# A change to a kernel

A Trainium2 kernel in raw Bass. Each change is traced through the code before it is run; then its result is given, and at the end why.

## The inputs

From the reference program:

~~~python
kernel_name = 'mk_flamingo_gated_d1_seqx_r4_26d503'
~~~

The reference program's inputs, by name, type and shape:

~~~text
x: float32 [4, 512, 512]
ctx_1024: float32 [4, 512, 256]
g_xattn: float32 [1]
g_ffn: float32 [1]
L0_xattn_in_proj_w: float32 [512, 256]
L0_xattn_conv_w: float32 [512, 4]
L0_xattn_conv_b: float32 [512]
L0_xattn_x_proj_w: float32 [48, 512]
L0_xattn_dt_proj_w: float32 [512, 16]
L0_xattn_dt_proj_b: float32 [512]
L0_xattn_A_log: float32 [512, 16]
L0_xattn_D: float32 [512]
L0_ffn_gate_weight: float32 [64, 512]
L0_ffn_inv_mapping: int32 [8, 8]
L0_ffn_mask_up_W: float32 [8, 512, 8]
L0_ffn_gate_W: float32 [8, 352, 512]
L0_ffn_gate_qa: float32 [8, 8, 8, 512]
L0_ffn_gate_qb: float32 [8, 8, 352, 8]
L0_ffn_gate_scale: float32 [8, 352]
L0_ffn_up_W: float32 [8, 352, 512]
L0_ffn_up_qa: float32 [8, 8, 8, 512]
L0_ffn_up_qb: float32 [8, 8, 352, 8]
L0_ffn_up_scale: float32 [8, 352]
L0_ffn_down_W: float32 [8, 512, 352]
L0_ffn_down_qa: float32 [8, 8, 8, 352]
L0_ffn_down_qb: float32 [8, 8, 512, 8]
L0_ffn_down_scale: float32 [8, 512]
L0_ffn_sh_gate_W: float32 [704, 512]
L0_ffn_sh_up_W: float32 [704, 512]
L0_ffn_sh_down_W: float32 [512, 704]
~~~

## The kernel

This version passes the check below. Parts that the changes do not touch are left out, as marked.

~~~python
from contextlib import ExitStack
import concourse.bass as bass
from concourse import mybir
F32 = mybir.dt.float32
F32R = mybir.dt.float32r
I32 = mybir.dt.int32
ALU = mybir.AluOpType
ACT = mybir.ActivationFunctionType
AX_X = mybir.AxisListType.X
P = 128
B, L, H = 4, 512, 512
HC = H // P
# ... lines 13 to 15 left out
NF, NK, NR = 8, 8, 8
# ... lines 17 to 19 left out
I = 352
IC = 3
IW = [min(P, I - P * m) for m in range(IC)]
NX = NF + 2
EPS = 1e-5
HALF = P // 2
GU = 2 * HC * I
D_W, D_QA, D_QB, D_S = 0, IC * H, IC * H + IC * P, IC * H + IC * P + H
D_SPLIT, D_ALL = D_S, D_S + H
PRE_IN, PRE_XP, PRE_DT, PRE_ALL = 0, 2 * H, 3 * H, 4 * H
R_QA, R_QB, R_S = 0, HC * P, HC * P + I
R_MU, R_SEL = R_S + I, R_S + I + H
# ... lines 32 to 34 left out
def gated_ssm_moe(nc, x, ctxT, gu, dd, pre, rr, cst, inv, out):
    with ExitStack() as ctx:
        def sb(name, shape, dt=F32):
            return ctx.enter_context(nc.sbuf_tensor(name, shape, dt))
        def sem(name):
            return ctx.enter_context(nc.semaphore(name))
        def dram(name, shape):
            return nc.dram_tensor(name, shape, F32, kind="Internal").ap()
        NB = NX * B
# ... lines 44 to 62 stand in the diff
        ws_d = dram("ws_d", [NE, NR, L])
        bc_d = dram("bc_d", [B, NS, 2, L])
        cs = sb("cs", [P, C_ALL])
        inv_i = sb("inv_i", [NE, NE], I32)
        pm = sb("pm", [NE, NE])
        a_neg = sb("a_neg", [P, HC * NS])
        cwh, cbh = sb("cwh", [P, HC * TAPS]), sb("cbh", [P, HC])
        gwx = sb("gwx", [P, HC, 3 * NE], F32R)
        sel2 = sb("sel2", [P, NE])
        mr1, mlo = sb("mr1", [P, 1]), sb("mlo", [P, 1])
        gw = cs[:, C_GW:C_GW + HC * NE].rearrange("p (c n) -> p c n", c=HC)
        tgx, tgf = sb("tgx", [P, 1]), sb("tgf", [P, 1])
        xx = [sb("xx%d" % k, [P, LC, H]) for k in range(2)]
        xnb = sb("xnb", [P, 2, HC, L], F32R)
        xn_h, xn_l = xnb[:, 0], xnb[:, 1]
        wr, ws = sb("wr", [P, 2, L]), sb("ws", [P, 2, L], F32R)
        aw, dawf = sb("aw", [P, L]), sb("dawf", [P, L])
        inv_f = dawf[0:NE, 0:NE]
        awp = sb("awp", [P, 2, L], F32R)
        aw_h, aw_l = awp[:, 0], awp[:, 1]
        rnd, daw_s = sb("rnd", [P, L], F32R), sb("daw_s", [P, L], F32R)
        tt = sb("tt", [P, 2, L])
        muT = tt[:].rearrange("p a l -> p (a l)")[:, 0:HC * 3 * HALF].rearrange("p (c n) -> p c n", c=HC)
        hhl = sb("hhl", [P, 2, IC, L], F32R)
        hh, hl = hhl[:, 0], hhl[:, 1]
        delta, du = sb("delta", [P, HC, L]), sb("du", [P, HC, L])[:]
        yx = sb("yx", [P, HC, L + TAPS - 1])
        y = yx[:, :, TAPS - 1:]
        z = sb("z", [P, HC, L])[:]
        zt = dawf
        NREP, NRING = 3, 4
        rep = sb("rep", [P, NREP, 2, L])[:]
        ring = sb("ring", [P, NRING, L])[:]
        bst, mv = sb("bst", [P, LC, 6]), sb("mv", [P, LC, 2])
        st = sb("st", [P, 8, LC])
        mx = sb("mx", [P, LC])
        sc = sb("sc", [P, LC, NE + 2])
        m8 = sb("m8", [P, LC, 8])
        g1, g2 = sb("g1", [P, LC * NF]), sb("g2", [P, LC * NF])
        scal = sb("scal", [P, LC, NF])
        lgT = aw
        rp = z[:, 0, 0:LC * (NE + 2)].rearrange("p (c n) -> p c n", c=LC)
        wd = z[:, 1, 0:LC * NE].rearrange("p (c n) -> p c n", c=LC)
        flat = ring[:, 2, 0:LC * NE].rearrange("p (g k) -> p g k", k=NK)
        fz = ring[:, 2, LC * NE:2 * LC * NE].rearrange("p (g k) -> p g k", k=NK)
        soft2 = wr[:, 1].rearrange("p (c a n) -> p c a n", c=LC, a=2)
        wdT = ring[0:NE, 2]
# ... lines 110 to 117 stand in the diff
        bcs = zt[0:HALF, :]
        w_e = [z[:, 0:2], z[:, 2:4]]
        half = [slice(0, 2), slice(2, 4)]
        def u_of(nb):
            return xx[1] if nb == 0 else xx[nb % 2]
# ... lines 123 to 126 left out
        raw_0 = [
            ("gm0", 1, rflat[:, 0:1024], -1, -1, -1, -1), ("gm1", 1, rflat[:, 1024:2048], -1, -1, -1, -1),
            ("gm2", 1, rflat[:, 2048:2816], -1, -1, -1, -1), ("dw", 1, gflat[:, 0:1536], -1, -1, -1, -1),
            ("gm0", 2, xflat[:, 0:1024], -1, -1, 5, 6), ("gm1", 2, xflat[:, 1024:2048], -1, -1, 9, 10),
            ("gm2", 2, xflat[:, 0:768], 4, -1, 13, 14), ("qa", 2, xflat[:, 1536:2048], 5, -1, 16, 17),
            ("dq", 2, xflat[:, 0:1408], 6, 20, 21, 22), ("dw", 2, xflat[:, 0:1536], 8, -1, 28, 29),
            ("qb", 2, xflat[:, 1344:2048], 9, 36, 37, 38), ("gm0", 0, xflat[:, 0:1024], 9, -1, 40, 41),
            ("gm1", 0, xflat[:, 1024:2048], 10, -1, 44, 45), ("gm2", 0, xflat[:, 0:768], 11, -1, 48, 49),
            ("dw", 0, xflat[:, 512:2048], 13, -1, 55, 57)]
        place_0 = {(k_, s_): n_ for n_, (k_, s_) in enumerate((q_[0], q_[1]) for q_ in raw_0)}
# ... lines 137 to 147 left out
        def down_bank(s, tc):
            return (b_g1, b_u1, b_q if s % NX >= 2 else b_d, b_u0)[tc]
        DONE = (3, 0, 1, 2)
        def xn_bank(nb, hc):
            return b_yt[hc] if nb == 0 else ba[hc % 2]
        dma_cst, dma_ctx, dma_pre, dma_wz, dma_bc, dma_wst, dma_gqs, dma_out = (
            sem(n) for n in ("dma_cst", "dma_ctx", "dma_pre", "dma_wz", "dma_bc", "dma_wst", "dma_gqs", "dma_out"))
        dma_x, dma_mu, dma_mq, act_z0 = (sem(n) for n in ("dma_x", "dma_mu", "dma_mq", "act_z0"))
        dma_stg, dma_gq, dma_wr, dma_ws = (
            [sem(n + str(k)) for k in range(2)] for n in ("dma_stg", "dma_gq", "dma_wr", "dma_ws"))
        dma_s0 = [sem("dma_s0_%d" % k) for k in range(4)]
        act_s0, pool_s0, pool_sc0, dma_pst, dma_prl = (
            sem(n) for n in ("act_s0", "pool_s0", "pool_sc0", "dma_pst", "dma_prl"))
        dma_rep = [sem("dma_rep%d" % k) for k in range(NREP)]
        dma_t = {k: sem("dma_" + k) for k in tile_of}
        dma_st = {k: sem("st_" + k) for k in tile_of}
        set_dve, set_act, act_gw = (sem(n) for n in ("set_dve", "set_act", "act_gw"))
        dma_raw, act_hi, lo_done = ([sem(n + str(k)) for k in range(4)] for n in ("dma_raw", "act_hi", "lo_done"))
        pool_scale = sem("pool_scale")
        pe_mu, act_mu, pe_gp, pe_gq, act_gq, dve_gq = (
            sem(n) for n in ("pe_mu", "act_mu", "pe_gp", "pe_gq", "act_gq", "dve_gq"))
        pe_qa, pe_gu, pe_a, pe_dn = (sem(n) for n in ("pe_qa", "pe_gu", "pe_a", "pe_dn"))
        dve_aw, act_aw, dve_awl, dve_dawf, act_daw, dve_daw = (
            sem(n) for n in ("dve_aw", "act_aw", "dve_awl", "dve_dawf", "act_daw", "dve_daw"))
        act_tanh, dve_g2, dve_h, act_hh, dve_hl, dve_dn = (
            sem(n) for n in ("act_tanh", "dve_g2", "dve_h", "act_hh", "dve_hl", "dve_dn"))
        act_c = sem("act_c")
        act_da, pool_dbu, dve_scan, dve_p, pool_y, pe_ys = (
            sem(n) for n in ("act_da", "pool_dbu", "dve_scan", "dve_p", "pool_y", "pe_ys"))
        act_pre, dve_lo_in, pool_lo_x, act_ctx, pool_ctx, pe_in, act_xs, act_cv, dve_cv, act_tc = (
            sem(n) for n in ("act_pre", "dve_lo_in", "pool_lo_x", "act_ctx", "pool_ctx", "pe_in", "act_xs", "act_cv",
                             "dve_cv", "act_tc"))
        dve_u, act_u, pool_ul, pe_xd, act_sr, act_bc, dve_s, pe_dt, act_abs, act_relu = (
            sem(n) for n in ("dve_u", "act_u", "pool_ul", "pe_xd", "act_sr", "act_bc", "dve_s", "pe_dt", "act_abs",
                             "act_relu"))
        dve_ul, dve_relu, dve_nx = (sem(n) for n in ("dve_ul", "dve_relu", "dve_nx"))
        act_ev, dve_w, act_ln, dve_du, act_d_u = (sem(n) for n in ("act_ev", "dve_w", "act_ln", "dve_du", "act_d_u"))
        dve_bn, dve_st, act_sqrt, act_zn, act_tz, dve_z, dve_y3 = (
# ... lines 186 to 191 stand in the diff
            sem(n) for n in ("dve_ft", "act_fe", "pe_sT", "act_wT", "act_rs", "dve_ss"))
        def need(eng, s_, v):
            if v > 0:
                eng.wait_ge(s_, v)
        def dt_bank(nb, m):
# ... lines 197 to 202 left out
        def is_routed(s):
            return s % NX >= 2
        def rho(s):
            return NF * (s // NX) + s % NX - 2
        def body_of(r):
            return NX * (r // NF) + 2 + r % NF
        def w_index(s):
            return NF + s % NX if s % NX < 2 else s % NX - 2
        def from_scratch(s):
            return s >= NX or s == 1 or s == 2
        def loads(kind, s):
            if kind in ("dq", "qa", "qb"):
                return 1 if s == 2 else rho(s) - NF + 2
            return s if s < NX else s - NX + 3
        piece, slot_of, use_of, before = {}, [], [], []
        in_order = [(k, s_) for s_ in range(3, NX) for k in ("qa", "gm0", "gm1", "gm2", "qb", "dw", "dq")]
        for k_, q_ in enumerate(in_order):
            piece[q_] = k_
            slot_of.append(k_ % 4)
            same = [j_ for j_ in range(k_) if slot_of[j_] == slot_of[k_]]
            use_of.append(len(same) + 1)
# ... lines 224 to 229 stand in the diff
                return NF if few else NX
            return max(1, s - 2) if few else max(3, s)
        def free(eng, kind, s):
            prev = s - 1 if kind not in ("dq", "qb") or s % NX != 2 else s - 3
            if kind[0] == "g":
                need(eng, pe_gu, IC * (s - 1) + int(kind[2]) + 1)
            elif kind == "dw" or kind == "dq":
                need(eng, pe_dn, LC * (prev + 1))
            elif kind == "qa":
                need(eng, pe_qa, rho(s))
            else:
                need(eng, pe_gu, IC * (prev + 1))
        def ready(eng, kind, s):
            if from_scratch(s):
                eng.wait_ge(dma_t[kind], 16 * loads(kind, s))
            elif s == 0:
                eng.wait_ge(pool_s0, place_0[kind, 0] + 1)
            else:
                eng.wait_ge(lo_done[slot_of[piece[kind, s]]], use_of[piece[kind, s]])
# ... lines 249 to 258 left out
        def three(w_h, w_l, v_h, v_l):
            return ((w_h, v_h), (w_h, v_l), (w_l, v_h))
        block = ctx.enter_context(nc.Block())
        @block.sync
        def _(sp):
# ... lines 264 to 272 left out
            def raw_load(k):
                kind, s = in_order[k]
                if before[k] >= 0:
                    sp.wait_ge(lo_done[slot_of[k]], use_of[k] - 1)
                elif slot_of[k] < 2:
# ... lines 278 to 281 left out
                src = raw_of(kind, w_index(s))
                dst = raw[slot_of[k]]
                if kind[0] == "g":
                    dst = dst[:, 0:width[kind]].rearrange("p (a i) -> p a i", a=2 * HC)
                elif kind == "dq":
                    dst = dst[:, 0:D_ALL - D_QA]
                elif kind == "qb":
                    dst = dst[:, 0:2 * I]
                else:
                    dst = dst[:, 0:width[kind]]
                sp.dma_start(dst, src).then_inc(dma_raw[slot_of[k]], 16)
            def raw_load_0(n):
                kind, s, dst, gone = raw_0[n][0:4]
                if n == 0:
                    sp.wait_ge(dve_lo_in, 1)
                    sp.wait_ge(pool_lo_x, 1)
                elif n == 3:
                    sp.wait_ge(pool_ctx, 2)
                elif n == 4:
                    sp.wait_ge(dve_du, 2)
# ... lines 302 to 322 stand in the diff
                need(sp, pe_gp, 2 * (e - 1) + j + 1)
                sp.dma_start(raw[j][:, 0:HC * I], gu[e][:, j * HC * I:(j + 1) * HC * I]).then_inc(dma_stg[j], 16)
            def stage_mu(e):
                need(sp, pe_mu, e)
                sp.dma_start(stg_mu, rr[e][:, R_MU:R_MU + H]).then_inc(dma_mu, 16)
            def stage_qa(e):
                need(sp, pe_gq, e)
# ... lines 330 to 333 left out
            def gq_load(s):
                r = rho(s)
                if r >= 2:
                    sp.wait_ge(pe_gu, IC * (body_of(r - 2) + 1))
                sp.wait_ge(dma_gqs, 16 * NF)
                sp.dma_start(gqt[r % 2][:].bitcast(F32), scr_gq[r % NF]).then_inc(dma_gq[r % 2], 16)
            def w_load(s):
                r, b, e = rho(s), s // NX, s % NX - 2
                k = r % 2
                need(sp, dve_dawf, r - 1)
                if r >= 2:
                    sp.wait_ge(pe_gu, IC * (body_of(r - 2) + 1))
                sp.wait_ge(dma_wst, 64 * (b + 1))
                src = w_d[b][e * NK:(e + 1) * NK, :].unsqueeze(1).broadcast_to([NK, NR, L])
# ... lines 348 to 350 left out
                for h in range(2):
                    sp.dma_start(wr[h * HALF:(h + 1) * HALF, k], src).then_inc(dma_wr[k], 16)
            def w_store(b):
# ... lines 354 to 361 left out
                for r_, rows in ((0, slice(0, HALF)), (1, slice(0, HALF)), (2, slice(HALF, P))):
                    sp.dma_start(ws_d[:, r_, :], ss[rows].bitcast(F32)).then_inc(dma_wst, 16)
# ... lines 364 to 485 left out
        def _(pe):
            mm = nc.tensor.matmul
# ... lines 488 to 605 left out
            def up(s, m, j):
                out_b = (bg, bu)[j][m]
                if m == 0 and j == 1:
                    need(pe, dve_dn, LC * (s - 1) + 1)
                n = 0
                for c in range(HC):
                    if m == 0 and j == 0 and s % NX == 0:
                        pe.wait_ge(dve_xnl, HC * (s // NX) + c + 1)
                    o = (j * HC + c) * IW[m]
                    for w, v in three(gm[m][:, 0, o:o + IW[m]], gm[m][:, 1, o:o + IW[m]], xn_h[:, c], xn_l[:, c]):
                        i = mm(out_b[0:IW[m], :], w, v, start=(n == 0), stop=(n == 11 and not is_routed(s)))
                        n += 1
                return i
            def up_waits(s, m):
                ready(pe, "gm%d" % m, s)
                if m == 0:
                    need(pe, dve_h, IC * s)
                    if s > 0 and is_routed(s - 1):
                        pe.wait_ge(dve_dawf, rho(s - 1) + 1)
                elif m == 1:
                    need(pe, dve_dn, LC * (s - 1) + 3)
                else:
                    pe.wait_ge(dve_h, IC * s + 1)
            def adapters(s, m):
# ... lines 630 to 635 left out
                for j, out_b in ((0, bg[m]), (1, bu[m])):
                    rows = slice(j * HALF, (j + 1) * HALF)
# ... lines 638 to 641 left out
                for k, (hl_, v) in enumerate(((0, aw_h), (0, aw_l), (1, aw_h))):
                    for j, out_b in ((0, bg[m]), (1, bu[m])):
                        rows = slice(j * HALF, (j + 1) * HALF)
                        i = mm(out_b[0:IW[m], :], qbt[rows, hl_, cols], v[rows, :], start=False, stop=(k == 2))
                return i
            def qa(s):
                r = rho(s)
# ... lines 649 to 655 left out
                for c in range(HC):
                    o = c * P
                    for w, v in three(qat[:, 0, o:o + P], qat[:, 1, o:o + P], xn_h[:, c], xn_l[:, c]):
                        mm(b_q[:], w, v, start=(n == 0), stop=False)
                        n += 1
            def qa_mask(s):
                r = rho(s)
                pe.wait_ge(dma_gq[r % 2], 16 * (r // 2 + 1))
                pe.wait_ge(dma_ws[r % 2], 32 * (r // 2 + 1))
                mm(b_q[:], gqt[r % 2][:, I:GQ], ws[:, r % 2], start=False, stop=True).then_inc(pe_qa, 1)
            def adapter_a(s, m):
                pe.wait_ge(dve_hl, IC * s + m + 1)
                if m == 0:
                    ready(pe, "dq", s)
                    pe.wait_ge(dve_h, IC * s + IC)
# ... lines 671 to 677 stand in the diff
                    i.then_inc(pe_a, 1)
            def down(s, tc, ms=range(IC)):
                t = slice(tc * P, (tc + 1) * P)
                if 0 in ms:
                    if tc == 0:
                        ready(pe, "dw", s)
                        pe.wait_ge(dve_h, IC * s + 2)
                    elif tc == 2:
                        if not is_routed(s):
                            need(pe, dve_dn, LC * s)
                        elif s % NX < NX - 1:
                            pe.wait_ge(dve_aw, rho(s) + 2)
                        elif s // NX < B - 1:
                            pe.wait_ge(dve_x1, LC * (s // NX + 2))
# ... lines 692 to 701 stand in the diff
                               stop=(n == 8 and not is_routed(s)))
                        n += 1
# ... lines 704 to 715 stand in the diff
                up(s, 0, 0)
                logits_T(b)
                up(s, 0, 1).then_inc(pe_gu, 1)
                logits(b)
                up_waits(s, 1)
                up(s, 1, 0)
                if pre_:
                    in_proj(b + 1, (0, 1))
                up(s, 1, 1).then_inc(pe_gu, 1)
                up_waits(s, 2)
                up(s, 2, 0)
                up(s, 2, 1).then_inc(pe_gu, 1)
                if pre_:
                    in_proj(b + 1, (2, 3))
                down(s, 0, (0, 1))
                down(s, 1, (0, 1))
                weights_transposed(b)
                pe.wait_ge(dve_hl, IC * s + IC)
                down(s, 3).then_inc(pe_dn, 1)
                down(s, 0, (2,)).then_inc(pe_dn, 1)
                down(s, 1, (2,)).then_inc(pe_dn, 1)
                down(s, 2).then_inc(pe_dn, 1)
            def shared_1(b, pre_):
                s = NX * b + 1
                up_waits(s, 0)
                up(s, 0, 0)
                places(b)
                up(s, 0, 1).then_inc(pe_gu, 1)
                up_waits(s, 1)
                up(s, 1, 0)
                up(s, 1, 1).then_inc(pe_gu, 1)
                soft_transposed(b)
                up_waits(s, 2)
                up(s, 2, 0)
                if pre_:
                    x_proj(b + 1)
                up(s, 2, 1).then_inc(pe_gu, 1)
# ... lines 753 to 755 left out
                down(s, 0, (0, 1))
                down(s, 1, (0, 1))
                pe.wait_ge(dve_hl, IC * s + IC)
                down(s, 3).then_inc(pe_dn, 1)
                if pre_:
                    dt_proj(b + 1, (2, 3))
                qa_mask(s + 1)
                down(s, 0, (2,)).then_inc(pe_dn, 1)
                down(s, 1, (2,)).then_inc(pe_dn, 1)
# ... lines 765 to 772 stand in the diff
                up(s, 1, 0)
                if post:
                    y_transposed(b + 1)
                up(s, 1, 1)
                adapters(s, 1).then_inc(pe_gu, 1)
                up_waits(s, 2)
                up(s, 2, 0)
                up(s, 2, 1)
                adapters(s, 2).then_inc(pe_gu, 1)
                if e < NF - 1:
                    qa(s + 1)
                    qa_mask(s + 1)
                down(s, 0, (0, 1))
                down(s, 1, (0, 1))
                for m in range(IC):
# ... lines 788 to 800 stand in the diff
            in_proj(0, range(HC))
            pe.wait_ge(pool_lo_x, 1)
            x_proj(0)
            dt_proj(0, range(HC))
            mask_T(0)
            for k in range(5):
                mask_products(0, k)
            for T in range(64):
# ... lines 809 to 813 left out
                if T < HC:
                    pe.wait_ge(act_d_u, T + 1)
                    pe.wait_ge(dve_relu, HC)
                    mm(four[T][:], ident, y[:, T, :], start=True, stop=False, skip_group_check=True)
                pe.wait_ge(dve_p, T + 1)
                mm(four[T % 4][:], ident, ring[:, T % NRING], start=False, stop=(T >= 60),
# ... lines 820 to 829 left out
        def _(act):
            def f(out_, in_, func, **k):
                return nc.scalar.activation(out_, in_, func, **k)
            def rounded(out_, in_):
                return f(out_, in_, ACT.Copy)
            def hi(kind, s):
                k = piece[kind, s]
                act.wait_ge(dma_raw[slot_of[k]], 16 * use_of[k])
# ... lines 838 to 852 stand in the diff
                need(act, dve_scan, t - 1)
                dc, n = T % 4, T // 4
                if T == 0 or T == 2:
                    act.wait_ge(dve_du, 2 * nb + T // 2 + 1)
                f(ba[T % 2][:], delta[:, dc, :], ACT.Exp, scale=a_neg[:, dc * NS + n:dc * NS + n + 1]).then_inc(act_da, 1)
            def rep_load(nb, n):
                N = NS * nb + n
                need(act, pool_dbu, 4 * (N - NREP + 1))
                need(act, act_c, N - NREP + 1)
# ... lines 862 to 865 left out
            def c_copy(nb, n):
                N = NS * nb + n
                act.wait_ge(dma_rep[N % NREP], 16 * (N // NREP + 1))
                need(act, dve_p, 4 * N)
# ... lines 870 to 878 left out
                    if T % 4 == 2 and 3 <= (T + 6) // 4 < NS:
                        rep_load(nb, (T + 6) // 4)
            def round_ctx(nb):
                act.wait_ge(dma_ctx, 16 * (nb + 1))
# ... lines 883 to 889 stand in the diff
                need(act, dve_y3, HC * nb)
                for m in ms:
                    act.wait_ge(pe_in, HC * nb + m + 1)
                    f(y[:, m, :], ba[m % 2][:], ACT.Copy).then_inc(act_xs, 1)
# ... lines 894 to 900 left out
            def u_hi(nb, ms):
                for m in ms:
                    act.wait_ge(dve_u, HC * nb + m + 1)
                    rounded(u_h[m], u_of(nb)[:, m, :]).then_inc(act_u, 1)
            def state_rows(nb):
                act.wait_ge(pe_xd, nb + 1)
                rounded(s_r, ba[0][:]).then_inc(act_sr, 1)
# ... lines 908 to 950 left out
            def xn_hi(nb, hcs):
                need(act, pe_gu, IC * NX * nb)
                for hc in hcs:
                    act.wait_ge(pe_xnT, HC * nb + hc + 1)
                    rounded(xn_h[:, hc], xn_bank(nb, hc)[:]).then_inc(act_xnh, 1)
# ... lines 956 to 969 left out
            def soft_rows(b):
                act.wait_ge(pe_sT, b + 1)
                rounded(rnd[:], b_q[:]).then_inc(act_rs, 1)
                f(wT, b_q[0:NE, :], ACT.Copy).then_inc(act_wT, 1)
            def mu_copy(e):
                act.wait_ge(pe_mu, e + 1)
                need(act, pe_gq, e)
                f(muT[:, :, HALF:P].rearrange("p c (k r) -> p c k r", r=NR)[:, :, :, 0:3],
                  b_d[:].rearrange("p (c a r) -> p c a r", c=HC, r=NR)[:, :, 0:NK, 0:3], ACT.Copy).then_inc(act_mu, 1)
            def gq_round(e):
                act.wait_ge(pe_gq, e + 1)
                rounded(rnd[:, 0:GQ], b_d[:, 0:GQ]).then_inc(act_gq, 1)
            def tanh(s, m):
                w = IW[m]
                act.wait_ge(pe_gu, IC * s + m + 1)
                need(act, dve_hl, IC * s + (0, -1, 1)[m])
                f(tt[0:w, m % 2, :], bg[m][0:w, :], ACT.Tanh, scale=0.5).then_inc(act_tanh, 1)
            def h_hi(s, m):
                w = IW[m]
                need(act, pe_dn, LC * s)
                act.wait_ge(dve_h, IC * s + m + 1)
                rounded(hh[0:w, m], tt[0:w, m % 2, :]).then_inc(act_hh, 1)
            def aw_hi(s):
                r = rho(s)
                act.wait_ge(dve_aw, r + 1)
                act.wait_ge(pe_gu, IC * s)
# ... lines 996 to 1002 stand in the diff
                if pre_:
                    round_ctx(b + 1)
                tanh(s, 0)
                h_hi(s, 0)
# ... lines 1007 to 1109 left out
            rounded(pr[:, 0, 0:PRE_XP], pre_raw[:, 0:PRE_XP]).then_inc(act_pre, 1)
            rounded(pr[:, 0, PRE_XP:PRE_ALL], pre_raw[:, PRE_XP:PRE_ALL]).then_inc(act_pre, 1)
            act.wait_ge(set_dve, SETUP_DVE)
            rounded(gwx[:, :, NE:2 * NE], gw).then_inc(act_gw, 1)
            rounded(gwx[:, :, 2 * NE:3 * NE], aw[:, 0:HC * NE].rearrange("p (c n) -> p c n", c=HC)).then_inc(act_gw, 1)
            rounded(ss, aw[:]).then_inc(act_z0, 1)
# ... lines 1116 to 1134 left out
            for T in range(64):
# ... lines 1136 to 1146 left out
                for n in range(4, len(raw_0)):
                    if T == raw_0[n][5]:
# ... lines 1149 to 1160 left out
        def _(pool):
            v = nc.gpsimd
            def lo(out_, whole, hi_):
                return v.tensor_tensor(out_, whole, hi_.bitcast(F32), ALU.subtract)
            def lo_piece(kind, s):
                k = piece[kind, s]
                t = tile_of[kind]
# ... lines 1168 to 1181 stand in the diff
                kind, src = raw_0[n][0], raw_0[n][2]
                pool.wait_ge(dma_s0[n % 4], 16 * (n // 4 + 1))
                o, w = (IC * P, H) if kind == "dq" else (0, I)
                q, s_ = src[:, o:o + w], src[:, o + w:o + 2 * w]
                v.tensor_tensor(q, q, s_, ALU.mult).then_inc(pool_sc0, 1)
            def scale(kind, s):
                k = piece[kind, s]
                pool.wait_ge(dma_raw[slot_of[k]], 16 * use_of[k])
                o, n = (IC * P, H) if kind == "dq" else (0, I)
                q, s_ = raw[slot_of[k]][:, o:o + n], raw[slot_of[k]][:, o + n:o + 2 * n]
                v.tensor_tensor(q, q, s_, ALU.mult).then_inc(pool_scale, 1)
            def ctx_lo(nb):
                for c in range(DM // P):
                    pool.wait_ge(act_ctx, 2 * nb + c + 1)
                    lo(ctx_l[c], ctx_raw[:, c], ctx_h[c]).then_inc(pool_ctx, 1)
            def u_lo(nb, ms):
                for m in ms:
                    pool.wait_ge(act_u, HC * nb + m + 1)
                    lo(u_l[m], u_of(nb)[:, m, :], u_h[m]).then_inc(pool_ul, 1)
            def dbu(nb, T):
# ... lines 1202 to 1206 left out
                if nb == 0:
                    need(pool, pe_ys, T - NRING + 1)
                elif T >= NRING:
                    pool.wait_ge(pool_y, 64 * (nb - 1) + T - NRING + 1)
                v.tensor_tensor(ring[:, T % NRING], du[:, T % 4, :], rep[:, N % NREP, 0], ALU.mult).then_inc(pool_dbu, 1)
            def add_y(nb, T):
# ... lines 1213 to 1218 left out
                v.tensor_tensor(yd, yd, ring[:, T % NRING], ALU.add).then_inc(pool_y, 1)
# ... lines 1220 to 1222 left out
            lo(pr[:, 1, o], pre_raw[:, o], pr[:, 0, o]).then_inc(pool_lo_x, 1)
# ... lines 1224 to 1242 left out
            for b in range(B - 1):
# ... lines 1244 to 1272 left out
                if b == 0:
                    scale("dq", NX - 1)
        @block.vector
        def _(dve):
            v = nc.vector
            tt_ = v.tensor_tensor
            def stt(out_, a, s_, b_, op0, op1):
                return v.scalar_tensor_tensor(out=out_, in0=a, scalar=s_, in1=b_, op0=op0, op1=op1)
            def lo(out_, whole, hi_):
                return tt_(out_, whole, hi_.bitcast(F32), ALU.subtract)
            def chain(s_, base):
                done = [0]
                def step(ins, wait=True):
                    done[0] += 1
                    ins.then_inc(s_, 1)
                    if wait:
                        dve.wait_ge(s_, base + done[0])
                return step
            def lo_piece(kind, s):
# ... lines 1292 to 1297 stand in the diff
                w = ring[:, T % NRING]
                dve.wait_ge(act_da, t + 1)
                dve.wait_ge(pool_dbu, t + 1)
                v.tensor_tensor_scan(w, ba[T % 2][:], w, 0.0, ALU.mult, ALU.add).then_inc(dve_scan, 1)
            def c_mult(nb, T):
# ... lines 1303 to 1305 left out
                tt_(w, w, c_bank(nb)[:], ALU.mult).then_inc(dve_p, 1)
# ... lines 1307 to 1311 left out
            def row_sums(u, src, c):
                v.bn_stats(bst[:, c, :], src[:, c, :]).then_inc(dve_bn, 1)
            def variances(u):
# ... lines 1315 to 1318 left out
                step(v.tensor_scalar(st[:, 0, :], mv[:, :, 1], EPS, None, ALU.add))
# ... lines 1320 to 1328 left out
            def conv(nb, pair):
                for j in range(TAPS - 1):
                    k = TAPS - 2 - j
                    for m in (2 * pair, 2 * pair + 1):
                        w = cwh[:, m * TAPS + k:m * TAPS + k + 1]
                        src = yx[:, m, k:k + L]
# ... lines 1335 to 1338 left out
                        stt(delta[:, m, :], src, w, delta[:, m, :], ALU.mult, ALU.add).then_inc(dve_cv, 1)
            def make_u(nb, ms):
                if nb >= 2:
                    dve.wait_ge(dma_out, 16 * LC * (nb - 1))
                for m in ms:
                    dve.wait_ge(act_tc, HC * nb + m + 1)
                    stt(u_of(nb)[:, m, :], du[:, m, :], 1.0, delta[:, m, :], ALU.add, ALU.mult).then_inc(dve_u, 1)
            def lo_state(nb):
                dve.wait_ge(act_bc, nb + 1)
                stt(s_st, s_r.bitcast(F32), mlo[:], ba[0][:], ALU.mult, ALU.add).then_inc(dve_s, 1)
            def one_plus(nb):
                for q in range(2):
                    dve.wait_ge(act_ev, 2 * nb + q + 1)
                    v.tensor_scalar(w_e[q], du[:, half[q], :], 1.0, None, ALU.add).then_inc(dve_w, 1)
            def rest_of_w(nb):
                for q in range(2):
                    dve.wait_ge(act_ln, 2 * nb + q + 1)
                    stt(w_e[q], w_e[q], 1.0, du[:, half[q], :], ALU.subtract, ALU.subtract).then_inc(dve_w, 1)
            def softplus(nb):
# ... lines 1358 to 1361 left out
                for q in range(2):
                    dve.wait_ge(dve_w, 8 * nb + 4 + q + 1)
                    tt_(delta[:, half[q], :], delta[:, half[q], :], w_e[q], ALU.add).then_inc(dve_w, 1)
            def delta_u(nb):
                dve.wait_ge(dve_w, 8 * nb + 8)
                tt_(du, delta[:], u_of(nb)[:], ALU.mult).then_inc(dve_du, 2)
            def u_lo_0(ms):
                for m in ms:
                    dve.wait_ge(act_u, m + 1)
                    lo(u_l[m], u_of(0)[:, m, :], u_h[m]).then_inc(dve_ul, 1)
# ... lines 1372 to 1376 left out
            def softplus_0(q):
                dve.wait_ge(act_ln, q + 1)
                stt(w_e[q], w_e[q], 1.0, du[:, half[q], :], ALU.subtract, ALU.subtract).then_inc(dve_w, 1)
# ... lines 1380 to 1383 left out
                tt_(delta[:, half[q], :], delta[:, half[q], :], w_e[q], ALU.add).then_inc(dve_w, 1)
                dve.wait_ge(dve_w, 3 * q + 5)
                tt_(du[:, half[q], :], delta[:, half[q], :], u_of(0)[:, half[q], :], ALU.mult).then_inc(dve_du, 1)
            def norm_x1_0(cs_):
                dve.wait_ge(dve_st, 2 * STAT_STEPS)
                for c in cs_:
                    v.tensor_scalar(delta[:, c, :], xx[0][:, c, :], st[:, 6, c:c + 1], st[:, 7, c:c + 1], ALU.mult,
                                    ALU.add).then_inc(dve_nx, 1)
            def gate_z(nb, c):
                dve.wait_ge(act_tz, LC * nb + c + 1)
                stt(z[:, c], zt[:], 1.0, z[:, c], ALU.add, ALU.mult).then_inc(dve_z, 1)
            def gated(nb):
# ... lines 1396 to 1398 left out
                for dc in range(HC):
                    if nb == 0:
                        dve.wait_ge(pe_ys, 61 + dc)
                    src = four[dc][:] if nb == 0 else y[:, dc, :]
                    tt_(du[:, dc, :], src, z[:, dc], ALU.mult).then_inc(dve_y3, 1)
            def add_ssm(nb):
                for lc in range(LC):
                    dve.wait_ge(pe_yt, LC * nb + lc + 1)
                    xt = xx[nb % 2][:, lc, :]
                    stt(xt, b_yt[lc][:], tgx[:], xt, ALU.mult, ALU.add).then_inc(dve_x1, 1)
# ... lines 1409 to 1411 left out
            def xn_lo(nb, hcs):
                for hc in hcs:
                    dve.wait_ge(act_xnh, HC * nb + hc + 1)
                    lo(xn_l[:, hc], xn_bank(nb, hc)[:], xn_h[:, hc]).then_inc(dve_xnl, 1)
# ... lines 1416 to 1450 left out
            def soft_lo(b):
                dve.wait_ge(act_wT, b + 1)
                stt(ss, rnd[:].bitcast(F32), mlo[:], b_q[:], ALU.mult, ALU.add).then_inc(dve_ss, 1)
            def hidden(s, m, mid=()):
                w = IW[m]
                t = tt[0:w, m % 2, :]
                dve.wait_ge(act_tanh, IC * s + m + 1)
                stt(t, t, 1.0, bg[m][0:w, :], ALU.add, ALU.mult).then_inc(dve_g2, 1)
                dve.wait_ge(dve_g2, IC * s + m + 1)
                stt(t, t, 0.5, bu[m][0:w, :], ALU.mult, ALU.mult).then_inc(dve_h, 1)
                if mid:
                    steps(s // NX + 1, mid)
                dve.wait_ge(act_hh, IC * s + m + 1)
                lo(hl[0:w, m], t, hh[0:w, m]).then_inc(dve_hl, 1)
            def add_down(s):
                if s < 0:
                    return
                b, r_ = s // NX, is_routed(s)
                for k, tc in enumerate(DONE):
                    dve.wait_ge(pe_dn, LC * s + k + 1)
                    s_ = scal[:, tc, s % NX - 2:s % NX - 1] if r_ else tgf[:]
                    xt = xx[b % 2][:, tc, :]
                    stt(xt, down_bank(s, tc)[:], s_, xt, ALU.mult, ALU.add).then_inc(dve_dn, 1)
            def aw_first(s):
                r = rho(s)
                dve.wait_ge(pe_qa, r + 1)
                dve.wait_ge(dma_wr[r % 2], 32 * (r // 2 + 1))
                tt_(aw[:], b_q[:], wr[:, r % 2], ALU.mult).then_inc(dve_aw, 1)
            def aw_low(s):
                dve.wait_ge(act_aw, rho(s) + 1)
                lo(aw_l, aw[:], aw_h).then_inc(dve_awl, 1)
            def daw_first(s):
                r = rho(s)
# ... lines 1484 to 1491 stand in the diff
                stt(gqt[e % 2][:], rnd[:, 0:GQ].bitcast(F32), mr1[:], b_d[:, 0:GQ], ALU.mult, ALU.add
                    ).then_inc(dve_gq, 1)
            def shared_0(b, pre_):
                s = NX * b
# ... lines 1496 to 1591 left out
            v.tensor_scalar(cwh[:], cs[:, C_CW:C_CW + HC * TAPS], 0.5, None, ALU.mult).then_inc(set_dve, 1)
            v.tensor_scalar(cbh[:], cs[:, C_CB:C_CB + HC], 0.5, None, ALU.mult).then_inc(set_dve, 1)
            v.tensor_copy(inv_f, inv_i[:]).then_inc(set_dve, 1)
            v.tensor_reduce(mr1[:], ident.rearrange("p (a r) -> p a r", r=NR)[:, :, 1], AX_X, ALU.add).then_inc(set_dve, 1)
            v.tensor_reduce(mlo[:], ident[:, HALF:P], AX_X, ALU.add).then_inc(set_dve, 1)
            tt_(sel2[:], ident[:, 0:NE], ident[:, NE:P], ALU.add).then_inc(set_dve, 1)
            dve.wait_ge(set_dve, 10)
            v.tensor_scalar(pm[:], inv_f, cs[0:NE, C_IO:C_IO + 1], None, ALU.is_equal).then_inc(set_dve, 1)
            v.tensor_scalar(mr1[:], mr1[:], -1.0, None, ALU.mult).then_inc(set_dve, 1)
            v.tensor_scalar(mlo[:], mlo[:], -1.0, None, ALU.mult).then_inc(set_dve, 1)
            dve.wait_ge(set_act, 1)
            v.tensor_scalar(a_neg[:], a_neg[:], -1.0, None, ALU.mult).then_inc(set_dve, 1)
            dve.wait_ge(act_pre, 1)
            lo(pr[:, 1, 0:PRE_XP], pre_raw[:, 0:PRE_XP], pr[:, 0, 0:PRE_XP]).then_inc(dve_lo_in, 1)
# ... lines 1606 to 1610 left out
            lo(gwx[:, :, 0:NE], gw, gwx[:, :, NE:2 * NE]).then_inc(act_gw, 1)
# ... lines 1612 to 1620 left out
            softplus_0(0)
            softplus_0(1)
            for T in range(64):
                steps(0, (T,))
                if T == 1:
# ... lines 1626 to 1631 stand in the diff
            gated(0)
            add_ssm(0)
            variances(1)
            scales(1, False)
            norm_x1_0((2, 3))
# ... lines 1637 to 1643 left out
def kernel(**inputs):
# ... lines 1645 to 1677 left out
    for s in range(2):
        rows = slice(s * I, (s + 1) * I)
# ... lines 1680 to 1698 left out
    for n, a in arrays.items():
        a = np.ascontiguousarray(a)
        feed[f"in_{n}"] = a
        args.append(nc.dram_tensor(f"in_{n}", a.shape, mybir.dt.from_np(a.dtype), kind="ExternalInput").ap())
    args.append(nc.dram_tensor("out_0", x.shape, F32, kind="ExternalOutput").ap())
# ... lines 1704 to 1706 left out
~~~

## The check

Each version is built for the chip and then run in the instruction-level simulator with its race detector on. The run must end, and the outputs must be finite and agree with the reference within bounds. A version can fail by a data race, a semaphore race, a deadlock, NaN or inf, wrong values, a read of memory that it has not written, or a refusal by the build. The simulator fills memory that was never written with NaN and refuses most reads of bytes that still belong to an earlier tile.

## Change 1, to the kernel above

~~~diff
--- before.py
+++ after.py
@@ -44,19 +44,26 @@
         GQ = I + P
         RAW = IC * H
         PW = [2 * HC * IW[m] for m in range(IC)]
-        Q_D = IC * P + H
+        QA = IC * P
+        Q_D = QA + H
+        Q_ALL = Q_D + QA
+        W2 = slice(2 * H, 3 * H)
+        C0, C0B, C0C, C1 = (slice(k * 32, (k + 1) * 32) for k in range(4))
+        HID = slice(0, IW[2])
         gm = [sb("gm%d" % m, [P, 2, PW[m]], F32R) for m in range(IC)]
-        dwt, dqt = sb("dwt", [P, 2, RAW], F32R), sb("dqt", [P, 2, Q_D], F32R)
+        dwt, dqt = sb("dwt", [P, 2, RAW], F32R), sb("dqt", [P, Q_ALL], F32R)
         qat, qbt = sb("qat", [P, 2, HC * P], F32R), sb("qbt", [P, 2, I], F32R)
         gqt = [sb("gqt%d" % k, [P, GQ], F32R) for k in range(2)]
         tile_of = {"gm0": gm[0], "gm1": gm[1], "gm2": gm[2], "dw": dwt, "dq": dqt, "qa": qat, "qb": qbt}
         width = {"gm0": PW[0], "gm1": PW[1], "gm2": PW[2], "dw": RAW, "dq": Q_D, "qa": HC * P, "qb": I}
+        hold_x = sb("hold_x", [P, L], F32R)
         raw = [sb("raw%d" % k, [P, RAW]) for k in range(2)]
         with nc.sbuf_tensor("pr", [P, 2, PRE_ALL], F32R) as pr:
             pass
         raw += [sb("raw%d" % k, [P, RAW]) for k in (2, 3)]
         sb("pr_rest", [P, 2 * PRE_ALL - 2 * RAW])
-        scr = {k: dram("scr_" + k, [NX if k[0] == "g" or k == "dw" else NF, P, 2 * width[k]]) for k in tile_of}
+        scr = {k: dram("scr_" + k, [NX if k[0] == "g" or k == "dw" else NF, P, Q_ALL if k == "dq" else 2 * width[k]])
+               for k in tile_of}
         scr_pr = dram("scr_pr", [P, 2 * PRE_ALL])
         scr_gq = dram("scr_gq", [NF, P, GQ])
         w_d = dram("w_d", [B, NE, L])
@@ -110,8 +117,7 @@
         wT = aw[0:NE, :]
         ss = ws[:, 1]
         ctx_raw = ring[:, 0:2]
-        hold = [dqt[:].rearrange("p a n -> p (a n)")[:, m * L:(m + 1) * L] for m in range(HC - 1)]
-        hold.append(qbt[:].rearrange("p a n -> p (a n)")[:, 0:L])
+        hold = [dqt[:, 0:L], dqt[:, L:2 * L], qbt[:].rearrange("p a n -> p (a n)")[:, 0:L], hold_x[:]]
         ctx_h, ctx_l = hold[0:2], hold[2:4]
         u_h, u_l = [aw_h, aw_l, daw_s[:], ws[:, 0]], hold
         s_r, s_st = ring[:, 3].bitcast(F32R), aw_h
@@ -186,6 +192,7 @@
             sem(n) for n in ("dve_bn", "dve_st", "act_sqrt", "act_zn", "act_tz", "dve_z", "dve_y3"))
         pe_yt, dve_x1, act_nx, pe_xnT, act_xnh, dve_xnl = (
             sem(n) for n in ("pe_yt", "dve_x1", "act_nx", "pe_xnT", "act_xnh", "dve_xnl"))
+        dve_q3 = sem("dve_q3")
         pe_lgT, act_lgT, pe_lg, dve_rt, act_ex, pe_wdT, act_wdT, pe_fl = (
             sem(n) for n in ("pe_lgT", "act_lgT", "pe_lg", "dve_rt", "act_ex", "pe_wdT", "act_wdT", "pe_fl"))
         dve_ft, act_fe, pe_sT, act_wT, act_rs, dve_ss = (
@@ -224,6 +231,8 @@
             before.append(same[-1] if same else -1)
         def scaled(kind, s):
             return 2 * (s - 3) + (1 if kind == "qb" else 2)
+        def stored(kind):
+            return 32 if kind in ("dw", "dq") else 16
         def stored_before(kind, s):
             few = kind in ("dq", "qa", "qb")
             if s >= NX:
@@ -302,21 +311,46 @@
                     sp.wait_ge(act_d_u, HC)
                 elif n > 5:
                     sp.wait_ge(pool_s0, gone + 1)
+                    if raw_0[gone][0] == "dq":
+                        sp.wait_ge(dve_q3, 1)
                 if kind[0] == "g":
                     dst = dst.rearrange("p (a i) -> p a i", a=2 * HC)
                 sp.dma_start(dst, raw_of(kind, w_index(s))).then_inc(dma_s0[n % 4], 16)
             def store(kind, s):
+                if kind == "dw":
+                    to = scr[kind][w_index(s)].rearrange("p (a n) -> p a n", a=2)
+                    rows = slice(0, P) if s <= 2 else HID
+                    sp.dma_start(to[:, :, 0:2 * H], dwt[:, :, 0:2 * H].bitcast(F32)).then_inc(dma_st[kind], 16)
+                    sp.dma_start(to[rows, :, W2], dwt[rows, :, W2].bitcast(F32)).then_inc(dma_st[kind], 16)
+                    return
+                if kind == "dq":
+                    to = scr[kind][w_index(s)]
+                    if s == 2:
+                        sp.dma_start(to[:, 0:QA], dqt[:, 0:QA].bitcast(F32)).then_inc(dma_st[kind], 16)
+                        sp.dma_start(to[:, QA:Q_ALL], dqt[:, QA:Q_ALL].bitcast(F32)).then_inc(dma_st[kind], 16)
+                    else:
+                        to_w = scr["dw"][w_index(s)].rearrange("p (a n) -> p a n", a=2)
+                        sp.dma_start(to, dqt[:].bitcast(F32)).then_inc(dma_st[kind], 16)
+                        sp.dma_start(to_w[C1, :, W2], dwt[C1, :, W2].bitcast(F32)).then_inc(dma_st[kind], 16)
+                    return
                 sp.dma_start(scr[kind][w_index(s)], tile_of[kind][:].bitcast(F32).rearrange("p a n -> p (a n)")
                              ).then_inc(dma_st[kind], 16)
             def store_0(n):
                 sp.wait_ge(pool_s0, n + 1)
+                if raw_0[n][0] == "dq":
+                    sp.wait_ge(dve_q3, 1)
                 store(*raw_0[n][0:2])
             def raw_store(k):
                 sp.wait_ge(lo_done[slot_of[k]], use_of[k])
                 store(*in_order[k])
             def load(kind, s):
                 free(sp, kind, s)
-                sp.wait_ge(dma_st[kind], 16 * stored_before(kind, s))
+                sp.wait_ge(dma_st[kind], stored(kind) * stored_before(kind, s))
+                if kind == "dw" and s >= NX:
+                    sp.wait_ge(dma_st["dq"], stored("dq") * NF)
+                if kind == "dq":
+                    sp.dma_start(dqt[:].bitcast(F32), scr[kind][w_index(s)]).then_inc(dma_t[kind], 16)
+                    return
                 sp.dma_start(tile_of[kind][:].bitcast(F32).rearrange("p a n -> p (a n)"), scr[kind][w_index(s)]
                              ).then_inc(dma_t[kind], 16)
             def stage(e, j):
@@ -671,7 +705,7 @@
                 k = slice(0, IW[m])
                 o = m * P
                 n = 3 * m
-                for w, v in three(dqt[k, 0, o:o + P], dqt[k, 1, o:o + P], hh[k, m], hl[k, m]):
+                for w, v in three(dqt[k, o:o + P], dqt[k, Q_D + o:Q_D + o + P], hh[k, m], hl[k, m]):
                     i = mm(b_g0[:], w, v, start=(n == 0), stop=(n == 8))
                     n += 1
                 if m == IC - 1:
@@ -692,10 +726,10 @@
                     elif tc == 3:
                         pe.wait_ge(dve_h, IC * s + IC)
                 for m in ms:
-                    if tc == 0:
+                    if tc == 0 and not (m == IC - 1 and is_routed(s)):
                         pe.wait_ge(dve_hl, IC * s + m + 1)
                     n = 3 * m
-                    k = slice(0, IW[m])
+                    k = slice(0, P if is_routed(s) else IW[m])
                     o = m * H
                     for v, hl_ in ((hh, 0), (hl, 0), (hh, 1)):
                         i = mm(down_bank(s, tc)[:], v[k, m, t], dwt[k, hl_, o:o + H], start=(n == 0),
@@ -704,12 +738,7 @@
                 return i
             def adapter_b(s, tc):
                 t = slice(tc * P, (tc + 1) * P)
-                if tc == DONE[0]:
-                    pe.wait_ge(dve_daw, rho(s) + 1)
-                q = slice(IC * P, IC * P + H)
-                mm(down_bank(s, tc)[:], daw_s[:, t], dqt[:, 0, q], start=False, stop=False)
-                mm(down_bank(s, tc)[:], daw_s[:, t], dqt[:, 1, q], start=False, stop=True
-                   ).then_inc(pe_dn, 1)
+                mm(down_bank(s, tc)[:], daw_s[HID, t], dqt[HID, QA:Q_D], start=False, stop=True).then_inc(pe_dn, 1)
             def shared_0(b, pre_):
                 s = NX * b
                 up_waits(s, 0)
@@ -765,8 +794,9 @@
                 down(s, 2).then_inc(pe_dn, 1)
             def routed(b, e, post):
                 s = NX * b + 2 + e
-                up_waits(s, 0)
-                up(s, 0, 0)
+                if e == 0:
+                    up_waits(s, 0)
+                    up(s, 0, 0)
                 up(s, 0, 1)
                 adapters(s, 0).then_inc(pe_gu, 1)
                 up_waits(s, 1)
@@ -788,13 +818,17 @@
                     adapter_a(s, m)
                 if post:
                     xn_transposed(b + 1, (0, 1))
-                down(s, 0, (2,))
-                down(s, 1, (2,))
-                down(s, 2)
+                down(s, 2, (0, 1))
+                down(s, 3, (0, 1))
                 if post:
                     xn_transposed(b + 1, (2, 3))
-                down(s, 3)
+                if e < NF - 1:
+                    up_waits(s + 1, 0)
+                    up(s + 1, 0, 0)
+                pe.wait_ge(dve_daw, rho(s) + 1)
+                pe.wait_ge(act_daw, 3 * (rho(s) + 1))
                 for tc in DONE:
+                    down(s, tc, (2,))
                     adapter_b(s, tc)
             pe.wait_ge(set_dve, SETUP_DVE)
             pe.wait_ge(dve_lo_in, 1)
@@ -838,15 +872,33 @@
                 if kind in ("dq", "qb"):
                     act.wait_ge(pool_scale, scaled(kind, s))
                 free(act, kind, s)
-                need(act, dma_st[kind], 16 * stored_before(kind, s))
-                rounded(tile_of[kind][:, 0], raw[slot_of[k]][:, 0:width[kind]]).then_inc(act_hi[slot_of[k]], 1)
+                need(act, dma_st[kind], stored(kind) * stored_before(kind, s))
+                src = raw[slot_of[k]]
+                if kind == "dw":
+                    rounded(dwt[:, 0, 0:2 * H], src[:, 0:2 * H])
+                    rounded(dwt[HID, 0, W2], src[HID, W2]).then_inc(act_hi[slot_of[k]], 1)
+                    return
+                if kind == "dq":
+                    rounded(dqt[:, 0:Q_D], src[:, 0:Q_D])
+                    rounded(dwt[C1, 0, W2], src[C1, QA:Q_D]).then_inc(act_hi[slot_of[k]], 1)
+                    return
+                rounded(tile_of[kind][:, 0], src[:, 0:width[kind]]).then_inc(act_hi[slot_of[k]], 1)
             def hi_0(n):
                 kind, s, src = raw_0[n][0:3]
                 act.wait_ge(dma_s0[n % 4], 16 * (n // 4 + 1))
                 if kind in ("dq", "qb"):
                     act.wait_ge(pool_sc0, 1 if kind == "dq" else 2)
                 if n >= 4 and (kind[0] == "g" or kind == "dw"):
-                    act.wait_ge(dma_st[kind], 16 if s == 2 else 32)
+                    act.wait_ge(dma_st[kind], stored(kind) * (1 if s == 2 else 2))
+                if kind == "dq":
+                    act.wait_ge(dma_st["dw"], stored("dw"))
+                    rounded(dqt[:, 0:Q_D], src[:, 0:Q_D])
+                    rounded(dwt[C1, 0, W2], src[C1, QA:Q_D]).then_inc(act_s0, 1)
+                    return
+                if kind == "dw" and s == 2:
+                    rounded(dwt[:, 0, 0:2 * H], src[:, 0:2 * H])
+                    rounded(dwt[HID, 0, W2], src[HID, W2]).then_inc(act_s0, 1)
+                    return
                 rounded(tile_of[kind][:, 0], src[:, 0:width[kind]]).then_inc(act_s0, 1)
             def exp_tile(nb, T):
                 t = 64 * nb + T
@@ -883,7 +935,7 @@
                 if nb > 0:
                     need(act, pe_dn, LC * NX * (nb - 1))
                     for k in ("dq", "qb"):
-                        act.wait_ge(dma_st[k], 16 if nb == 1 else 16 * NF)
+                        act.wait_ge(dma_st[k], stored(k) * (1 if nb == 1 else NF))
                 for c in range(DM // P):
                     rounded(ctx_h[c], ctx_raw[:, c]).then_inc(act_ctx, 1)
             def in_evac(nb, ms):
@@ -996,7 +1048,9 @@
                 rounded(aw_h, aw[:]).then_inc(act_aw, 1)
             def daw_round(s):
                 act.wait_ge(dve_dawf, rho(s) + 1)
-                rounded(rnd[:], dawf[:]).then_inc(act_daw, 1)
+                rounded(daw_s[:], dawf[:]).then_inc(act_daw, 1)
+                rounded(hh[C1, 2], dawf[C1]).then_inc(act_daw, 1)
+                rounded(daw_s[C0B], dawf[C0]).then_inc(act_daw, 1)
             def shared_0(b, pre_):
                 s = NX * b
                 lgT_copy(b)
@@ -1168,14 +1222,19 @@
                 pool.wait_ge(act_hi[slot_of[k]], use_of[k])
                 lo(t[:, 1], raw[slot_of[k]][:, 0:width[kind]], t[:, 0]).then_inc(lo_done[slot_of[k]], 1)
             def parts_0(n):
-                return -(-width[raw_0[n][0]] // 512) if n >= 4 else 1
+                return 1 if raw_0[n][0] == "dq" else -(-width[raw_0[n][0]] // 512) if n >= 4 else 1
             def lo_0(n, part):
                 kind, src, t = raw_0[n][0], raw_0[n][2], tile_of[raw_0[n][0]]
                 w = width[kind] // parts_0(n)
                 o = slice(part * w, (part + 1) * w)
                 if part == 0:
                     pool.wait_ge(act_s0, n + 1)
-                i = lo(t[:, 1, o], src[:, o], t[:, 0, o])
+                if kind == "dq":
+                    i = lo(dqt[:, Q_D:Q_ALL], src[:, 0:QA], dqt[:, 0:QA])
+                elif kind == "dw" and raw_0[n][1] == 2 and part == 2:
+                    i = lo(dwt[HID, 1, W2], src[HID, W2], dwt[HID, 0, W2])
+                else:
+                    i = lo(t[:, 1, o], src[:, o], t[:, 0, o])
                 if part == parts_0(n) - 1:
                     i.then_inc(pool_s0, 1)
             def scale_0(n):
@@ -1292,6 +1351,16 @@
                 k = piece[kind, s]
                 t = tile_of[kind]
                 dve.wait_ge(act_hi[slot_of[k]], use_of[k])
+                src, done = raw[slot_of[k]], lo_done[slot_of[k]]
+                if kind == "dw":
+                    lo(dwt[:, 1, 0:2 * H], src[:, 0:2 * H], dwt[:, 0, 0:2 * H])
+                    lo(dwt[HID, 1, W2], src[HID, W2], dwt[HID, 0, W2]).then_inc(done, 1)
+                    return
+                if kind == "dq":
+                    lo(dqt[:, Q_D:Q_ALL], src[:, 0:QA], dqt[:, 0:QA])
+                    lo(dqt[C0B, QA:Q_D], src[C0, QA:Q_D], dqt[C0, QA:Q_D])
+                    lo(dwt[C1, 1, W2], src[C1, QA:Q_D], dqt[C1, QA:Q_D]).then_inc(done, 1)
+                    return
                 lo(t[:, 1], raw[slot_of[k]][:, 0:width[kind]], t[:, 0]).then_inc(lo_done[slot_of[k]], 1)
             def scan(nb, T):
                 t = 64 * nb + T
@@ -1484,8 +1553,16 @@
                 dve.wait_ge(pe_a, r + 1)
                 tt_(dawf[:], b_g0[:], wr[:, r % 2], ALU.mult).then_inc(dve_dawf, 1)
             def daw_low(s):
-                dve.wait_ge(act_daw, rho(s) + 1)
-                stt(daw_s[:], rnd[:].bitcast(F32), mlo[:], dawf[:], ALU.mult, ALU.add).then_inc(dve_daw, 1)
+                r = rho(s)
+                dve.wait_ge(act_daw, 3 * r + 1)
+                lo(daw_s[C0C], dawf[C0C], daw_s[C0C])
+                dve.wait_ge(act_daw, 3 * r + 2)
+                lo(hl[C1, 2], dawf[C1], hh[C1, 2]).then_inc(dve_daw, 1)
+            def q3_lo_0(n):
+                src = raw_0[n][2]
+                dve.wait_ge(act_s0, n + 1)
+                lo(dqt[C0B, QA:Q_D], src[C0, QA:Q_D], dqt[C0, QA:Q_D])
+                lo(dwt[C1, 1, W2], src[C1, QA:Q_D], dqt[C1, QA:Q_D]).then_inc(dve_q3, 1)
             def gq_split(e):
                 dve.wait_ge(act_gq, e + 1)
                 need(dve, dma_gqs, 16 * (e - 1))
@@ -1626,6 +1703,8 @@
                     gq_split(0)
                 if T % 9 == 0 and T > 0:
                     gq_split(T // 9)
+                if T == raw_0[place_0["dq", 2]][6]:
+                    q3_lo_0(place_0["dq", 2])
                 if T in (10, 14, 18, 22):
                     gate_z(0, (T - 10) // 4)
             c_mult(0, 63)
~~~

### Trace

1. Hunks in order.
 - Sizes: QA = 384, Q_D = 896, Q_ALL = 1280, quadrants C0 (0:32), C0B (32:64), C0C (64:96), C1 (96:128), HID 0:96, W2 = 1024:1536. dqt becomes [P, 1280]; hold_x is new; scr["dq"] is resized.
 - hold: two slices of dqt, one of qbt, and hold_x.
 - New semaphore dve_q3. stored() gives 32 for dw and dq.
 - SP: dve_q3 waits, split stores, load of dq, extra wait for dw loads at s >= NX.
 - PE: adapter_a slices, down with K = 128 for routed m = 2, one adapter_b matmul over HID, up(s+1,0,0) moved into body s.
 - ACT: hi, hi_0, round_ctx count, daw_round with three increments.
 - Pool: parts_0 and lo_0. DVE: lo_piece, daw_low, q3_lo_0 and its call at T == 22.

2. Arithmetic of the new layout. The old `stt(daw_s, rnd, mlo, dawf)` left high parts in rows 0:64 and low parts in 64:128 against the same dqt, so rows 64:128 of the adapter repeat rows 0:64. `w_load` also fills both halves of wr from one source.
 - Group 0 now: daw_s[C0] high times q high, daw_s[C0B] = round(dawf[C0]) times q low, daw_s[C0C] low times q high. That is the three-term product.
 - Group 1, through its copy C1: hh[C1,2], hl[C1,2] against dwt[C1, 0/1, W2], also three terms, inside the m = 2 matmul with K = 128.
 Only the low-low product is lost, so the values hold.

3. Sizes and legality. hold needs 2*512 = 1024 columns of dqt (1280) and 512 of qbt (704). dqt loses 512 fp32 per partition and hold_x adds 512, so space is unchanged. Partition starts are 0, 32, 64, 96; the two SBUF inputs of each new VectorE subtract start in one quadrant (src[C0] with dqt[C0], src[C1] with dqt[C1], dawf[C0C] with daw_s[C0C]). The output in another quadrant meets no stated prohibition, and the Trainium skill's hang rule concerns the inputs.

4. Initial pieces. For s = 1, dw is rounded in full and stored as two DMAs, so dma_st["dw"] = 32. Does dq (n = 8) overwrite dwt[C1] while that store reads it? hi_0 has `act.wait_ge(dma_st["dw"], stored("dw"))`, which is 32. Then q3_lo_0 writes dqt[C0B] and dwt[C1,1] after act_s0 >= 9. ACT's dq step is at T 21, DVE's at T 22, Pool's scale at T 20. Load n = 9 has gone = 8 and waits pool_s0 >= 9 and dve_q3 >= 1 before xflat is reused. dw for s = 2 writes only 0:2H and HID, and its store takes all 128 rows, C1 being already written. dw for s = 0 waits 64. The SP line that places store_0(3) is left out; it now has to come before T 21 rather than T 28. It is not shown to be late.

5. Later pieces. dw s = 3: wait dma_st["dw"] >= 32*3 = 96, which covers 1, 2, 0. dq s = 3: wait dma_st["dq"] >= 32 and pe_dn >= 4*3. dq s = 4: 64 and 16. The dq store includes dwt[C1], so a next write to C1 waits for that read. For s >= NX, dw load waits dma_st["dq"] >= 32*8, so the scratch C1 rows are complete and the last read of dwt[C1] is over. Each store's two increments come before the next store's, since the next rounding waits for the full count. No semaphore ambiguity.

6. Which engine takes the low parts of dq and dw pieces? Pool's generic lo_piece would take dqt[:, 1] as one column. Only DVE's version was adapted; the calling lines are left out, and nothing printed sends dq to Pool's lo_piece.

7. First read of the K = 128 operands. m = 2 of `down` reads hh[C1,2], hl[C1,2], dwt[C1]. Before it stand `pe.wait_ge(dve_daw, rho(s)+1)` and `act_daw, 3*(rho(s)+1)`; for s = 2 that is 1 and 3. hh is written by ACT's second increment, hl by the DVE instruction that increments dve_daw; the daw_s[C0C] subtract is ahead of it in DVE's strict FIFO. ready("dq") was waited in adapter_a. The removed dve_hl wait for m = 2 is covered by adapter_a's `dve_hl, IC*s + m + 1` at m = 2.

8. `daw_first` rewrites dawf after pe_a of the next routed body, and PE had waited for all three act_daw counts and dve_daw before reaching it.

9. ACT writes daw_s[:] and, two instructions later, daw_s[C0B]. Can the first write land second? The Trainium skill calls ScalarE's queue strict FIFO; its measured stale case is a read after a write, and here there is no read of the first value of C0B. A whole instruction on hh lies between, and PE waits for the third increment. DVE's in-place step on C0C waits 3r+1 and touches other partitions. This stays the least guarded pair, since no semaphore separates the two writes.

10. Moved up(s+1,0,0). Is b_g0 free? up_waits(s+1,0) needs dve_dawf >= rho(s)+1, whose instruction reads b_g0 and follows pe_a already issued. down banks are b_g1, b_u1, b_q, b_u0, never b_g0. Its other waits are dve_h 3(s+1), already due, and gm0 of s+1, whose tile is free at pe_gu 3s+1. A raw slot for gm0 (s+1) follows qb of s, four pieces back. Nothing printed makes gm0 wait on pe_dn of s, though ACT's and Pool's call order is left out. up(s+1,0,1) still waits dve_dn 4s+1 in the next body. At e = 7 no move happens, and e = 0 of the next batch does its own.

11. PSUM groups. m = 0 and 1 for tc 0, 1, 2, 3 open groups in four separate banks; m = 2 adds with n = 6..8 and adapter_b stops. The tc 2 wait on dve_aw rho(s)+2 (s = 2: 2) is met by qa(s+1), which precedes down. No bank holds two open groups.

12. round_ctx(1) waits dma_st 32 for dq and 16 for qb; for nb >= 2, 256 and 128. hold_x is read by PE only for ctx and u of earlier steps, ahead of later ACT waits on PE.

13. Weighing. No printed line gives a certain fault. Left open are the unseen call order for gm0 and store_0(3), which could give a hang, and the unguarded write pair in step 9, which could be called a race. The riskiest new access is the read of rows 96:128 of hh, hl and dwt; for hh and hl it is closed by the two waits `dve_daw` and `act_daw` ahead of the loop over DONE. The forecast is a pass.

Verdict before the run: it passes the check (chance of passing: 70 in 100).

### Result

The version failed with a data race.

~~~text
RaceCondition: Single-core race (core 0)
WRITE(daw_s) without proper synchronization with prior op WRITE(daw_s) which is Activation instruction #262, but this WRITE is only synchronized with Activation instructions through #258.
Prior Instruction I-9878 : ACT Activation wait:S[dve_dawf]>=1 out=[dt.float32r@daw_s_set:[[512, 128], [1, 512]]] in=[dt.float32@dawf_set:[[512, 128], [1, 512]], 0, 1, 0] func=ActivationFunctionType.Copy  update:S[act_daw]++1
Current Instruction I-9880 : ACT Activation out=[dt.float32r@daw_s_set+16384:[[512, 32], [1, 512]]] in=[dt.float32@dawf_set:[[512, 32], [1, 512]], 0, 1, 0] func=ActivationFunctionType.Copy  update:S[act_daw]++1
~~~

## Trying a fix

Step 9 of the trace found this pair. I-9878 is `rounded(daw_s[:], dawf[:])`, ACT #262, and I-9880, whose output offset 16384 is row 32, is `rounded(daw_s[C0B], dawf[C0])`. ACT is synchronized only through #258. The second write needs a wait for act_daw at `3 * rho(s) + 1`.

~~~diff
--- before.py
+++ after.py
@@ -1051,4 +1051,5 @@
                 rounded(daw_s[:], dawf[:]).then_inc(act_daw, 1)
                 rounded(hh[C1, 2], dawf[C1]).then_inc(act_daw, 1)
+                act.wait_ge(act_daw, 3 * rho(s) + 1)
                 rounded(daw_s[C0B], dawf[C0]).then_inc(act_daw, 1)
             def shared_0(b, pre_):
~~~

The wait counts the whole-tile write, so the rewrite of C0B follows its completion. The increment on hh[C1, 2] follows the counted one in the same queue, and all three counts per routed body stay as they were, so neither a hang nor an ambiguous count is expected. The other split roundings write separate bytes. What remains is a later fault that the first stop hid, in the reordered PE work or the dq and dw pieces whose call order is left out. Chance of passing: 77 in 100.

The patched version passed the check.

The passing run confirms that the self-wait closes the reported race and that no second fault stood behind it in this check; the patched version was not run on a chip. It cures the fault and leaves the three counts as they were. Rounding C0 and rows 64:128 separately would also keep the writes off C0B, at the price of another instruction.

## Why change 1 failed

The deciding rule comes from the message: the checker does not take program order on ScalarE as ordering two overlapping writes; between them must come a wait that covers the first one's completion, directly or through another engine that waited for it, or an explicit drain. Before the change `daw_round` wrote only rnd, once, and one `stt` on VectorE filled daw_s after a wait for act_daw.

Whether a chip is harmed is not settled. The Trainium skill's ScalarE page gives an overlap of about 93 ns for back-to-back ACTIVATEs, and a 512-column write to hh stands between the two, so harm looks unlikely.

The trace in hindsight. Step 9 reached the exact pair and then let it go. It argued that the queue is strict FIFO, that "there is no read of the first value of C0B", that "A whole instruction on hh lies between" and that PE waits for the third increment. It treated an intervening instruction as a guard for the checker.

PE's wait orders the reader after the third write. It says nothing of the first write against the third. FIFO order of a queue is not a wait on completion either.

The printed code shows the habit needed: `hidden` places `dve.wait_ge(dve_g2, IC * s + m + 1)` between two VectorE instructions on `t`, and `chain` waits on its own engine's semaphore after a step. `daw_round` had no such line between overlapping writes until the patched version.

Step 13 listed the pair as open but still forecast a pass. Its "No printed line gives a certain fault" was false, since both overlapping writes of `daw_round` were printed, and it named the read of rows 96:128 as the riskiest access instead of this pair.

To carry over. When a change makes ScalarE or VectorE write a whole buffer and later rewrite part of it, look for a wait or an explicit drain, ahead of the second write, that covers the first write's completion: the wait can be, for example, on the semaphore that the first write increments, or on one that another engine increments only after it has waited for the first write. An unrelated instruction between the writes, or a wait that only the consumer makes, does not satisfy this race check. On ScalarE or VectorE, two writes of one engine that do not overlap need no such wait.
